# A change to a kernel

A Trainium2 kernel in raw Bass. Each change is traced through the code before it is run; then its result is given, and at the end why.

## The inputs

From the reference program:

~~~python
kernel_name = 'mk_adaln_d1_jaxref_r4_8c4886'
_drawn_inputs = setup_inputs
def setup_inputs(seed: int=0):
    np.random.seed(seed)
    _w = jnp.asarray
    def _L0_attn_setup():
        import jax, jax.numpy as jnp
        import numpy as np
        B, S, D = (4, 512, 256)
        key = jax.random.key(seed)
        k1, k2 = jax.random.split(key)
        x = jax.random.normal(k1, (B, S, D), dtype=jnp.float32)
        W = jax.random.normal(k2, (2 * D, D), dtype=jnp.float32) * 0.02
        return {'x': x, 'W': W}
    _L0_attn_in = _L0_attn_setup()
    def _L0_ffn_setup():
        import jax, jax.numpy as jnp
        import numpy as np
        H = 256
        I = 128
        E = 32
        TOP_K = 6
        N_GROUP = 8
        TOPK_GROUP = 4
        SCALE = 2.5
        N_SHARED = 2
        SI = I * N_SHARED
        B, S = (2, 256)
        key = jax.random.key(seed)
        ks = jax.random.split(key, 8)
        x = jax.random.normal(ks[0], (B, S, H), jnp.float32)
        gate_weight = jax.random.normal(ks[1], (E, H), jnp.float32) * 0.02
        e_score_correction_bias = jax.random.normal(ks[2], (E,), jnp.float32) * 0.01
        experts_gate_up = jax.random.normal(ks[3], (E, 2 * I, H), jnp.float32) * 0.02
        experts_down = jax.random.normal(ks[4], (E, H, I), jnp.float32) * 0.02
        shared_gate_w = jax.random.normal(ks[5], (SI, H), jnp.float32) * 0.02
        shared_up_w = jax.random.normal(ks[6], (SI, H), jnp.float32) * 0.02
        shared_down_w = jax.random.normal(ks[7], (H, SI), jnp.float32) * 0.02
        return {'x': x, 'gate_weight': gate_weight, 'e_score_correction_bias': e_score_correction_bias, 'experts_gate_up': experts_gate_up, 'experts_down': experts_down, 'shared_gate_w': shared_gate_w, 'shared_up_w': shared_up_w, 'shared_down_w': shared_down_w}
    _L0_ffn_in = _L0_ffn_setup()
    _L0_c = _w((lambda *s: np.random.randn(*s).astype(np.float32) * 0.05)(8, 256))
    _L0_wmod = _w((lambda *s: np.random.randn(*s).astype(np.float32) * 0.05)(256, 6 * 256) * 256 ** (-0.5))
    _d = {'L0_attn_x': _L0_attn_in['x'], 'L0_attn_W': _L0_attn_in['W'], 'L0_ffn_gate_weight': _L0_ffn_in['gate_weight'], 'L0_ffn_e_score_correction_bias': _L0_ffn_in['e_score_correction_bias'], 'L0_ffn_experts_gate_up': _L0_ffn_in['experts_gate_up'], 'L0_ffn_experts_down': _L0_ffn_in['experts_down'], 'L0_ffn_shared_gate_w': _L0_ffn_in['shared_gate_w'], 'L0_ffn_shared_up_w': _L0_ffn_in['shared_up_w'], 'L0_ffn_shared_down_w': _L0_ffn_in['shared_down_w'], 'L0_c': _L0_c, 'L0_wmod': _L0_wmod}
    _x0 = _d['L0_attn_x']
    _d['L0_attn_x'] = jax.random.normal(jax.random.fold_in(jax.random.key(seed), 1), (8, 512, 256), dtype=_x0.dtype)
    del _x0
    return _d
def setup_inputs(seed=0):
    import zlib
    import numpy as np
    out = dict(_drawn_inputs(seed))
    spreads = {}
    factors = {'L0_ffn_gate_weight': 8.0,
     'L0_ffn_e_score_correction_bias': 8.0,
     'L0_ffn_experts_gate_up': 8.0,
     'L0_ffn_experts_down': 8.0,
     'L0_ffn_shared_gate_w': 8.0,
     'L0_ffn_shared_up_w': 8.0,
     'L0_ffn_shared_down_w': 8.0}
    for name, (base, spread) in spreads.items():
        noise = np.random.default_rng([zlib.crc32(name.encode()), seed]).standard_normal(out[name].shape)
        drawn = base * np.exp(spread * noise) if base else spread * noise
        out[name] = jnp.asarray(drawn.astype(out[name].dtype))
    for name, factor in factors.items():
        out[name] = (out[name] * factor).astype(out[name].dtype)
    return out
~~~

## The kernel

This version passes the check below. Parts that the changes do not touch are left out, as marked.

~~~python
from contextlib import ExitStack
import concourse.bass as bass
from concourse import mybir
P = 128
ALU = mybir.AluOpType
ACT = mybir.ActivationFunctionType
AX = mybir.AxisListType
F32 = mybir.dt.float32
BF16 = mybir.dt.bfloat16
I32 = mybir.dt.int32
U32 = mybir.dt.uint32
I16 = mybir.dt.int16
LN_EPS = 1e-5
MIN_GATE = 0.25
MASKED = -1e30
NO_VALUE, CHOSEN = -3e38, -2e38
N_GROUP, TOPK_GROUP, TOP_K, ROUTE_SCALE = 8, 4, 6, 2.5
SA, CA, GA, SB, CB, GB = range(6)
# ... lines 19 to 25 stand in the diff
    E = gateT.shape[1]
    I = dnT.shape[1]
    SI = sdnT.shape[0]
    KD = D // P
    KI = SI // P
    NT = S // P
    T = B * S
    NM = 6 * D
    EG = E // N_GROUP
    CAP = T + P
    ROWS = E * CAP + P
    DEST, WEIGHT, ROW = D, D + E // 2, D + E // 2 + E
    BLOCKS = T * TOP_K // P + E
    NH = -(-BLOCKS // P)
# ... lines 40 to 46 stand in the diff
    FIRST_SUM = 16
    HALF_TURNS = NT // TILES
    SUMMED = (BLOCKS // XG - FIRST_SUM) // HALF_TURNS
    assert NH == 2 and E == PADS * (FULL // XG - PAD_TURN) and E == 1 << 5 and P == 1 << 7
    assert all(done_by(b) <= XG * (FIRST_SUM + HALF_TURNS * b - 2) for b in range(SUMMED))
    assert FIRST_SUM + HALF_TURNS * SUMMED == BLOCKS // XG and FULL < XG * FIRST_SUM
    with ExitStack() as ctx:
        def sb(name, shape, dt=F32):
            return ctx.enter_context(nc.sbuf_tensor(name, shape, dt))
        def sem(name):
            return ctx.enter_context(nc.semaphore(name))
        xs = sb("xs", [P, B * NT, D])
        gu_s = sb("gu_s", [P, KD, E, 2 * I])
        dn_s = sb("dn_s", [P, E, D])
        shared = sb("shared", [P, KD * 2 * SI + KI * D])
        sgu_s = shared[:, 0:KD * 2 * SI].rearrange("p (k n) -> p k n", k=KD)
        sdn_s = shared[:, KD * 2 * SI:].rearrange("p (k n) -> p k n", k=KI)
        gb_all = sb("gb_all", [P, B, D])
# ... lines 65 to 69 left out
        before = sb("before", [P, N_GROUP, N_GROUP])
# ... lines 71 to 86 left out
        probs = [early(S) for p in (0, 1)]
# ... lines 88 to 94 left out
        ga_all = sb("ga_all", [P, B, D])
        pad = sb("pad", [P, ROW])
        st = sb("st", [P, 2 * NT, 6])
        mv = sb("mv", [P, 2 * NT, 2])
        shift = sb("shift", [P, 2 * NT])
        modT = sb("modT", [P, 4, KD, B])
# ... lines 101 to 107 stand in the diff
        h2T = sb("h2T", [P, KD, S])
        negmax = sb("negmax", [P, NT])
# ... lines 110 to 116 stand in the diff
            "p (t g o) -> p t g o", t=NT, g=N_GROUP)
        by_experts = lambda at: routing[:, at:at + NT * E].rearrange("p (t e) -> p t e", t=NT)
        cgt, ceq = by_pairs(0), by_pairs(256)
        sfc, scores, weight, place_of, chosen_so_far = (by_experts(512 + NT * E * n) for n in range(5))
        gs = sb("gs", [P, NT, N_GROUP])
# ... lines 122 to 127 left out
        pos = [sb(f"pos{p}", [P, NT, TOP_K], I32) for p in (0, 1)]
        tsum = sb("tsum", [P, NT])
        ENTRIES = B * E
        count_i = routing[:, 0:ENTRIES + E].bitcast(I32).rearrange("p (b e) -> p b e", e=E)
        cum = routing[:, 0:ENTRIES]
        count = routing[:, 288:288 + ENTRIES + E].rearrange("p (b e) -> p b e", e=E)
        pick = routing[:, 288:288 + ENTRIES + 1]
        number = routing[:, 576:576 + ENTRIES]
        ahead = routing[:, 832:832 + ENTRIES]
        hit = ahead
        first = routing[:, 1088:1088 + ENTRIES + 1]
# ... lines 139 to 146 left out
        base_i = sb("base_i", [P, E], I32)
        expert_row = ga_all[0:1, 0, 0:NH * P].bitcast(I32)
        start_row = ga_all[0:1, 1, 0:NH * P].bitcast(I32)
        hT_row, KT_row = (buf[:].rearrange("p k s -> p (k s)") for buf in (hT, KT))
        values_row = V[:, 2:NT, :].rearrange("p t d -> p (t d)")
# ... lines 152 to 159 stand in the diff
        hs = [h2T[:, 0, P * (n + 2):P * (n + 3)] for n in (0, 1)]
        hsT = [h2T[:, 1, P * n:P * (n + 1)] for n in (0, 1)]
        dest = [sb(f"place{n}", [P, 1], I32) for n in range(XG)]
        wmod_s = gu_s[:, 0, 0:KD * NM // (2 * I), :].rearrange("p a n -> p (a n)").rearrange(
            "p (k n) -> p k n", k=KD)
        gate_dram = nc.dram_tensor("gate_dram", [2, B, D], F32)
        sorted_dram = nc.dram_tensor("sorted_dram", [ROWS, ROW], F32)
        y_dram = nc.dram_tensor("y_dram", [T * TOP_K, D], F32)
# ... lines 168 to 170 left out
        MODT = {SA: 0, CA: 1, SB: 2, CB: 3}
# ... lines 172 to 243 left out
        xg_loaded = [sem(f"xg_loaded{n}") for n in range(XG)]
# ... lines 245 to 248 left out
        hs_ready = sem("hs_ready")
        hs_turned = sem("hs_turned")
        hsT_ready = sem("hsT_ready")
        y_mm = sem("y_mm")
# ... lines 253 to 261 stand in the diff
        tile_gated = sem("tile_gated")
        rows_summed = sem("rows_summed")
        paired = sem("paired")
        summed = sem("summed")
        gated = sem("gated")
        out_ready = sem("out_ready")
        out_stored = sem("out_stored")
        waits_apart = sem("waits_apart")
        def apart(eng):
            eng.sem_inc(waits_apart, 1)
# ... lines 272 to 294 left out
        def run_blocks(eng, stages, skew, head, begin_turn=None, later=None, between=None, in_turn=None):
            deep = max(skew)
            nothing = lambda *at: None
            begin_turn, later, between, in_turn = (f or nothing for f in (begin_turn, later, between, in_turn))
            def one(r, q, k):
                for stage, s in zip(stages, skew):
                    if isinstance(r, int) and not 0 <= r - s < BLOCKS:
                        continue
                    stage(r - s, q + (k - s) // XG, (k - s) % XG, k - s)
            for q in range(head):
                begin_turn(q)
                for k in range(XG):
                    one(XG * q + k, q, k)
                    between(XG * q + k)
            with eng.Fori(head, FULL // XG) as q:
                begin_turn(q)
                for k in range(XG):
                    one(XG * q + k, q, k)
            later()
            with eng.Fori(FULL // XG, FIRST_SUM) as q:
                begin_turn(q)
                for k in range(XG):
                    one(XG * q + k, q, k)
            with eng.Fori(0, SUMMED) as b:
                for half in range(HALF_TURNS):
                    q = HALF_TURNS * b + (FIRST_SUM + half)
                    begin_turn(q)
                    for k in range(XG):
                        one(XG * q + k, q, k)
                        in_turn(b, half, k)
            if deep:
                begin_turn(BLOCKS // XG)
            for r in range(BLOCKS, BLOCKS + deep):
# ... lines 328 to 345 stand in the diff
            eng.dma_start(out.rearrange("b s d -> (b s) d")[bass.ds(n * P, P), :], tile_of(xs, 0, n)
                          ).then_inc(out_stored, 16)
        block = ctx.enter_context(nc.Block())
        @block.sync
        def _(sp):
# ... lines 351 to 353 left out
            for b in range(2):
                sp.dma_start(xs[:, NT * b:NT * (b + 1), :],
# ... lines 356 to 364 left out
            sp.dma_start(ga_all[:], gate_dram[0].partition_broadcast(P)).then_inc(ga_loaded, 16)
            for b in range(2, B):
                sp.dma_start(xs[:, NT * b:NT * (b + 1), :],
                             x[b].rearrange("(t p) d -> p t d", p=P)).then_inc(x_rest_loaded, 16)
            sp.dma_start(gb_all[:], gate_dram[1].partition_broadcast(P)).then_inc(gb_loaded, 16)
# ... lines 370 to 374 left out
            down_weights = lambda some: sp.dma_start(dn_s[:, some, :], dnT[some].rearrange("e p n -> p e n")
# ... lines 376 to 382 left out
            for p in (0, 1):
                sp.wait_ge(scattered[p], 16 * NT * TOP_K * (LEVELS // 2))
# ... lines 385 to 388 left out
            def first_rows_of_turn(q):
                _, regs = nc.values_load_multi_w_load_instructions(
                    start_row[0:1, bass.ds(q * XG, XG)], (mybir.EngineType.SP,), min_val=0, max_val=ROWS - P)
                first_row.update(enumerate(regs))
                if isinstance(q, int) and q < PAD_TURN:
                    return
                if pads_left:
                    sp.wait_ge(base_ready, 1)
                    _, last_rows = nc.values_load_multi_w_load_instructions(
                        base_i[0:1, bass.ds(PADS * (q - PAD_TURN), PADS)], (mybir.EngineType.SP,), min_val=0,
                        max_val=ROWS - P)
                    for row in last_rows:
                        sp.dma_start(sorted_dram[bass.ds(row, P), :], pad[:]).then_inc(padded, 16)
            def load_rows(i, q, n, at):
                if isinstance(i, int) and i == 6:
                    sp.wait_ge(attended, NT * B)
                if isinstance(i, int) and i == 7:
                    sp.wait_ge(share_hidden, KI * B)
                if not (isinstance(i, int) and i < XG):
                    sp.wait_ge(xg_turned, i - XG + 1)
                    apart(sp)
                    sp.wait_ge(hs_ready, i - XG + 1)
                    apart(sp)
                sp.dma_start(xg[n], sorted_dram[bass.ds(first_row[at], P), :]).then_inc(xg_loaded[n], 16)
            def last_rows_and_table():
                pads_left.clear()
                sp.wait_ge(padded, 16 * (E + 1))
                for p in (0, 1):
# ... lines 417 to 433 stand in the diff
                sp.dma_start(yt[k], outputs_of(LEFT + k)).then_inc(y_loaded[k], 16)
            sp.wait_ge(out_stored, 16 * B * NT)
        @block.gpsimd
        def _(pool):
# ... lines 438 to 448 left out
            g.iota(dest0[:], [[(P - 1) * TOP_K, NT]], base=0, channel_multiplier=TOP_K, **iota)
# ... lines 450 to 462 left out
            def scatter(b, p, tiles, columns=range(TOP_K)):
# ... lines 464 to 467 left out
                for t in tiles:
                    for j in columns:
                        g.indirect_dma_start(
                            out=sorted_dram[:, :], out_offset=bass.IndirectOffsetOnAxis(
                                ap=pos[p][:, t, j:j + 1].bitcast(U32), axis=0),
                            in_=rows[p][:, t, :], in_offset=None).then_inc(scattered[p], 16)
            def front(b, m, p):
                pass
            def attention(b, m, p, late, more):
                if not (isinstance(b, int) and b < 2):
                    scatter(b - 2, p, LATER)
                if late:
# ... lines 480 to 483 left out
            LAST_AT = {PIECES_AT + c * 5 // 2: c for c in range(NT * TOP_K)}
            assert max(LAST_AT) < FULL - 2 * XG
            def scatter_outputs(i, q, n, at):
# ... lines 487 to 490 left out
                g.indirect_dma_start(
                    out=y_dram[:, :], out_offset=bass.IndirectOffsetOnAxis(ap=dest[n][:, 0:1].bitcast(U32), axis=0),
                    in_=yb[n], in_offset=None, bounds_check=T * TOP_K - 1, oob_is_err=False
                    ).then_inc(y_scattered[n], 16)
                if isinstance(i, int) and i in LAST_AT:
                    c = LAST_AT[i]
                    scatter(B - 1, (B - 1) % 2, [c // TOP_K], [c % TOP_K])
            run_blocks(pool, [scatter_outputs], [0], FULL // XG - 1)
        @block.tensor
        def _(pe):
# ... lines 501 to 523 left out
            for j, n in enumerate((GA, GB)):
# ... lines 525 to 550 left out
            def back(source, bank_of, tiles):
                for t in tiles:
                    for k in range(KD):
                        at = D * (t % 2) + P * k
# ... lines 555 to 562 left out
            def share(b, c, to=2):
                if c == 0:
                    pe.wait_ge(V_ready, 2 * (b + 1) + 2 if not (isinstance(b, int) and b == B - 1) else 2 * B)
                elif to == 2:
                    pe.wait_ge(share_hidden, KI * b + c)
                for n in range(2):
                    for k in range(KD):
                        last = mm(bank[to + n][:], sgu_s[:, k, SI * n + P * c:SI * n + P * (c + 1)], h2T[:, k, :],
                                  start=(k == 0), stop=(k == KD - 1))
                last.then_inc(share_mm, 1)
# ... lines 573 to 576 left out
            def share_out(b):
                pe.wait_ge(share_hidden, KI * b + KI)
# ... lines 579 to 592 left out
            def turn_table(bank_of, columns):
                for c in columns:
                    for j, values in enumerate((table_e, table_r)):
                        at = P * (j * len(columns) + c - columns[0])
# ... lines 597 to 605 left out
            def attention(b, m, p, late, more):
# ... lines 607 to 644 left out
                if late:
                    pe.wait_ge(share_hidden, KI * b)
# ... lines 647 to 653 left out
                if late:
# ... lines 655 to 683 left out
            share(B - 1, 0)
            pe.wait_ge(o_scaled, NT * B)
            share(B - 1, 1, to=4)
# ... lines 687 to 691 left out
            expert_reg = [pe.alloc_register(f"expert{n}") for n in range(XG)]
            def load_expert(i, q, n, at):
                pe.reg_load(expert_reg[n], expert_row[0:1, bass.ds(i, 1)])
            def turn_rows(i, q, n, at):
# ... lines 696 to 700 left out
            def up(i, q, n, at):
                e = pe.snap(expert_reg[n], min_val=0, max_val=E - 1)
                pe.wait_ge(xgT_ready, i + 1)
                if isinstance(i, int) and i == 0:
                    pe.wait_ge(share_hidden, KI * (B - 1) + 1)
                for k in range(KD):
                    last = mm(bank[2 + n % 2][:, 0:2 * I], xgT[n % 2][:, P * k:P * (k + 1)],
                              gu_s[:, k, bass.ds(e, 1), :].rearrange("p a n -> p (a n)"), start=(k == 0),
                              stop=(k == KD - 1))
                last.then_inc(gu_mm, 1)
            def turn_hidden(i, q, n, at):
                pe.wait_ge(hs_ready, i + 1)
                if isinstance(i, int) and i == 0:
                    pe.wait_ge(share_hidden, KI * B)
                if not (isinstance(i, int) and i <= TABLE_TURNED):
                    pe.wait_ge(table_loaded, 2)
                nc.tensor.transpose(bank[4 + n % 2][:, 0:P], hs[n % 2], ident[:]).then_inc(hs_turned, 1)
                if isinstance(i, int) and i == TABLE_TURNED:
# ... lines 719 to 721 left out
            def down(i, q, n, at):
                e = pe.snap(expert_reg[n], min_val=0, max_val=E - 1)
# ... lines 724 to 727 left out
                if isinstance(i, int) and i == RANKS_AT:
                    rank_of(B - 1, rest[:, 0:NT * E], rest[:, NT * E:NT * E + E])
                if isinstance(i, int) and i == RANKS_AT + 2:
                    pe.wait_ge(rank_read, B)
                if isinstance(i, int) and 2 <= i - PIECES_AT < NT + 2:
                    pe.wait_ge(piece_gated, i - PIECES_AT - 1)
                if isinstance(i, int) and 0 <= i - PIECES_AT < NT:
# ... lines 735 to 741 stand in the diff
                for j in range(PE_ROWS):
                    last = mm(bank[k][:, 0:D], ident[:], y_row[k][j], start=(j == 0), stop=(j == PE_ROWS - 1))
                last.then_inc(rows_summed, 1)
            run_tiles(pe, [sum_rows])
        @block.scalar
        def _(act):
# ... lines 748 to 751 left out
            def normal(b, slot, ready):
                for t in range(NT):
                    a(normal_x[:, t, :], tile_of(xs, b, t), ACT.Identity, bias=shift[:, slot + t:slot + t + 1],
# ... lines 755 to 769 left out
            def return_h(b, p):
                if not (isinstance(b, int) and b < 2):
                    act.wait_ge(o_scaled, NT * (b - 1))
                for c, n in enumerate((6, 7)):
                    act.wait_ge(h_returned, 2 * b + c + 1)
                    copy(h[p][:, 2 * c:2 * c + 2, :].rearrange("p a d -> p (a d)"), bank[n][:]).then_inc(h_ready, 1)
            def return_rows(b, p, m):
                if not (isinstance(b, int) and b < 2):
                    act.wait_ge(scattered[p], 16 * NT * TOP_K * m)
                for c in range(2):
                    act.wait_ge(rows_returned, 2 * b + c + 1)
                    copy(rows[p][:, 2 * c:2 * c + 2, 0:D], bank[c][:].rearrange("p (a d) -> p a d", a=2)
                         ).then_inc(h2_ready, 1)
            def modulate(out, source, b, k, scale, offset):
                one = lambda n: modT[:, MODT[n], k, bass.ds(b, 1)]
                return a(out, source, ACT.Identity, bias=one(offset), scale=one(scale))
# ... lines 786 to 802 left out
            def share(b, c, to=2):
                if to != 2:
                    act.wait_ge(share_hidden, KI * b + c)
                act.wait_ge(share_mm, KI * b + c + 1)
                a(th[:], bank[to][:], ACT.Tanh, scale=0.5).then_inc(tanh_ready, 1)
            def attention(b, m, p, late, more):
# ... lines 809 to 822 left out
                if late:
                    share(b - 1, 0)
                copy_turned(0)
                exps(2)
                if late:
                    share(b - 1, 1)
# ... lines 829 to 852 left out
            share(B - 1, 0)
            share(B - 1, 1, to=4)
            def copy_rows(i, q, n, at):
# ... lines 856 to 859 left out
            def silu(i, q, n, at):
# ... lines 861 to 864 left out
            def copy_hidden(i, q, n, at):
# ... lines 866 to 869 left out
            def copy_out(i, q, n, at):
                act.wait_ge(y_mm, i + 1)
                if not (isinstance(i, int) and i < XG):
                    act.wait_ge(y_scattered[n], 16 * q)
                apart(act)
                copy(yb[n], bank[6 + n % 2][:, 0:D]).then_inc(y_ready, 1)
            def store_sums(b, half, k):
                if k == XG - 1:
                    for j in range(TILES):
# ... lines 879 to 885 stand in the diff
                store_tile(act, n)
            run_tiles(act, [store])
        @block.vector
        def _(dve):
# ... lines 890 to 892 left out
            link(v.tensor_scalar(sig_c[:], sig_c[:], 1.0, None, ALU.add))
            link(v.reciprocal(sig_c[:], sig_c[:]))
            v.tensor_tensor(silu_c[:], sig_c[:], cT_s[:], ALU.mult).then_inc(silu_c_steps, 1)
            dve.wait_ge(consts_ready, 1)
            STAT_STEPS = 5 + 3 * NEWTON
            def sums(b, tiles):
                for t in tiles:
                    last = v.bn_stats(st[:, t, :], tile_of(xs, b, t))
                return last
            def statistics(k, elements, tiles=range(NT)):
# ... lines 903 to 913 left out
                link(v.tensor_scalar(var, mv[:, 0:n, 1], LN_EPS, None, ALU.add))
                link(v.tensor_scalar(rs_i[:, 0:n], var.bitcast(I32), 1, None, ALU.logical_shift_right))
                link(v.tensor_scalar(y.bitcast(I32), rs_i[:, 0:n], -1.0, float(RSQRT_SEED), ALU.mult, ALU.add))
                for step in range(NEWTON):
                    link(v.tensor_tensor(rs_a[:, 0:n], y, y, ALU.mult))
                    link(v.scalar_tensor_tensor(out=rs_b[:, 0:n], in0=rs_a[:, 0:n], scalar=-0.5, in1=var,
                                                op0=ALU.mult, op1=ALU.mult))
                    link(v.scalar_tensor_tensor(out=y, in0=rs_b[:, 0:n], scalar=1.5, in1=y,
                                                op0=ALU.add, op1=ALU.mult))
                assert link.done[0] == STAT_STEPS, link.done
                v.scalar_tensor_tensor(out=shift[:, 0:n], in0=mv[:, 0:n, 0], scalar=-1.0, in1=y, op0=ALU.mult,
                                       op1=ALU.mult).then_inc(stats_ready, 1)
            def sum_ahead(b):
                for t in range(NT):
                    last = v.bn_stats(st[:, NT + t, :], tile_of(xs, b, t))
                last.then_inc(sums_ahead, 1)
            def turned_modulation(half):
                dve.wait_ge(modT_mm, half + 1)
                v.tensor_copy(modT[:, 2 * half], modT_bank[half][:, 0])
                v.tensor_scalar(modT[:, 2 * half + 1], modT_bank[half][:, 1], 1.0, None, ALU.add
                                ).then_inc(modT_ready, 1)
            def front(b, m, p):
# ... lines 936 to 938 left out
                link(v.tensor_scalar(sign, gate_bank[0:B, :], 0.0, 2.0, ALU.is_ge, ALU.mult))
                link(v.scalar_tensor_tensor(out=gates, in0=sign, scalar=1.0, in1=gate_bank[0:B, :], op0=ALU.subtract,
                                            op1=ALU.mult))
                link(v.tensor_scalar(gates, gates, MIN_GATE, None, ALU.max))
                v.scalar_tensor_tensor(out=gates, in0=sign, scalar=1.0, in1=gates, op0=ALU.subtract, op1=ALU.mult
                                       ).then_inc(gates_ready, 1)
            CHOOSE = 9
            def choose_groups(b, between=None):
                link = chain(dve, choose_steps, CHOOSE * b)
                dve.wait_ge(esig_ready, b + 1)
                link(v.tensor_scalar(esig[:], esig[:], 1.0, None, ALU.add))
                link(v.reciprocal(scores[:], esig[:]))
                link(v.tensor_tensor(sfc[:], scores[:], bias_s[:].to_broadcast([P, NT, E]), ALU.add))
                if between:
                    between()
                link(v.tensor_reduce(gs[:], sfc[:].rearrange("p t (g e) -> p t g e", e=EG), AX.X, ALU.max))
                pairs = [P, NT, N_GROUP, N_GROUP]
                other = gs[:].rearrange("p t (a o) -> p t a o", a=1).to_broadcast(pairs)
                this = gs[:].rearrange("p t (g a) -> p t g a", a=1).to_broadcast(pairs)
                v.tensor_tensor(cgt, other, this, ALU.is_gt)
                link(v.tensor_tensor(ceq, other, this, ALU.is_equal))
                link(v.tensor_tensor(ceq, ceq, before[:].rearrange("p (a g) o -> p a g o", a=1).to_broadcast(pairs),
                                     ALU.mult))
                link(v.tensor_tensor(cgt, cgt, ceq, ALU.add))
                link(v.tensor_reduce(rank[:], cgt, AX.X, ALU.add))
                link(v.tensor_scalar(rank[:], rank[:], float(TOPK_GROUP), None, ALU.is_lt))
                assert link.done[0] == CHOOSE, link.done
                v.tensor_tensor(masked[:, :, 0:E].rearrange("p t (g e) -> p t g e", e=EG),
                                sfc[:].rearrange("p t (g e) -> p t g e", e=EG),
                                rank[:].rearrange("p t (g a) -> p t g a", a=1)
                                .to_broadcast([P, NT, N_GROUP, EG]), ALU.mult).then_inc(sel_steps, 1)
            SELECT = 4
            def choose_experts(b, p):
                dve.wait_ge(sel_steps, SELECT * b + 1)
                apart(dve)
                for t in range(NT):
                    last = v.max(m8[:, t, :], masked[:, t, :])
                last.then_inc(sel_steps, 1)
                dve.wait_ge(sel_steps, SELECT * b + 2)
                v.memset(m8[:, :, TOP_K:8], NO_VALUE).then_inc(sel_steps, 1)
                dve.wait_ge(sel_steps, SELECT * b + 3)
                apart(dve)
                for t in range(NT):
                    last = v.match_replace(struck[:, t, :], m8[:, t, :], masked[:, t, :], CHOSEN)
                last.then_inc(sel_steps, 1)
                dve.wait_ge(sel_steps, SELECT * b + 4)
                v.tensor_scalar(sel[:], struck[:, :, 0:E], CHOSEN, None, ALU.is_equal).then_inc(sel_ready, 1)
# ... lines 986 to 992 left out
            def place(b, p):
# ... lines 994 to 1015 left out
                v.tensor_scalar(pos[p][:], p8[:, :, 0:TOP_K], -1.0, None, ALU.add).then_inc(pos_ready, 1)
            def share(b, c, to=2):
                dve.wait_ge(tanh_ready, KI * b + c + 1)
                if c == 0 and not (isinstance(b, int) and b == 0):
                    dve.wait_ge(share_added, b)
                    apart(dve)
                v.scalar_tensor_tensor(out=th[:], in0=th[:], scalar=1.0, in1=bank[to][:], op0=ALU.add, op1=ALU.mult
                                       ).then_inc(share_steps, 1)
                dve.wait_ge(share_steps, KI * b + c + 1)
                v.scalar_tensor_tensor(out=sh[:, c, :], in0=th[:], scalar=0.5, in1=bank[to + 1][:], op0=ALU.mult,
                                       op1=ALU.mult).then_inc(share_hidden, 1)
# ... lines 1027 to 1033 left out
            def add_share(b):
                dve.wait_ge(share_gated, b + 1)
                apart(dve)
                for c in range(NT // 2):
                    two = xs[:, bass.ds(NT * b + 2 * c, 2), :]
# ... lines 1039 to 1080 left out
            def write_column(piece, column):
# ... lines 1082 to 1086 left out
                table_link(v.scalar_tensor_tensor(out=table_e[:, column:column + 1], in0=level_f[:], scalar=-float(E),
                                                  in1=slot[:, 0:1], op0=ALU.mult, op1=ALU.add))
            def first_table():
# ... lines 1090 to 1099 left out
                dve.sem_inc(table_ready, 1)
            def take_table(turn, bank_of, columns, start, stop):
                dve.wait_ge(table_turned, turn)
                for j, row in enumerate((expert_row, start_row)):
                    at = P * j * len(columns)
                    last = v.tensor_copy(row[:, start:stop], bank_of[0:1, at:at + stop - start])
                last.then_inc(table_loaded, 1)
            def attention(b, m, p, late, more):
# ... lines 1108 to 1112 left out
                def output(i):
# ... lines 1114 to 1118 left out
                    v.scalar_tensor_tensor(out=t1, in0=attended_in(i)[:, 0:D], scalar=rinv[:, i:i + 1], in1=h[p][:, i, :],
                                           op0=ALU.mult, op1=ALU.add).then_inc(o_scaled, 1)
                    dve.wait_ge(o_scaled, NT * b + i + 1)
                    steps(v.tensor_tensor(t2[i % 2], t1, tile_of(ga_all, 0, b), ALU.mult))
                    v.tensor_tensor(tile_of(xs, b, i), tile_of(xs, b, i), t2[i % 2], ALU.add).then_inc(x2_ready, 1)
                if late:
                    choose_groups(b - 1)
                    share(b - 1, 0)
                    choose_experts(b - 1, 1 - p)
# ... lines 1128 to 1135 left out
                if late:
                    share(b - 1, 1)
                row_max(b, 3)
                output(1)
                if late:
# ... lines 1141 to 1159 left out
                if late:
# ... lines 1161 to 1163 left out
                if late:
# ... lines 1165 to 1170 left out
                if late:
# ... lines 1172 to 1174 left out
            for q in (0, 1):
                dve.wait_ge(x_loaded[q], 16)
                apart(dve)
            sum_ahead(1)
# ... lines 1179 to 1195 stand in the diff
                    dve.wait_ge(y_scattered[n], 16 * q)
                    apart(dve)
# ... lines 1198 to 1204 stand in the diff
                apart(dve)
                v.scalar_tensor_tensor(out=hs[n % 2], in0=sg[n % 2], scalar=xg[n][:, bass.ds(WEIGHT + e, 1)],
                                       in1=bank[2 + n % 2][:, I:2 * I], op0=ALU.mult, op1=ALU.mult).then_inc(hs_ready, 1)
            def gate_piece(t):
                dve.wait_ge(share_down, B + t)
                dve.wait_ge(y_ready, PIECES_AT + t + 1)
                dve.wait_ge(share_added, B - 1 + t)
                v.tensor_tensor(piece, bank[6 + (PIECES_AT + t) % 2][:, D:2 * D], gb_all[:, B - 1, :], ALU.mult
                                ).then_inc(piece_gated, 1)
                dve.wait_ge(piece_gated, t + 1)
                tile = xs[:, NT * (B - 1) + t, :]
                v.tensor_tensor(tile, tile, piece, ALU.add).then_inc(share_added, 1)
            def second_table(step):
                if step == 0:
                    count_rows(B, P - 1)
                elif step == 1:
                    count_blocks(B)
                elif step == 2:
                    table_link(v.tensor_tensor(count[:], count[:], per_level(in_first, B + 1), ALU.max))
                elif step == 3:
                    new_blocks(B)
                elif step == 4:
                    first_of(B)
                elif step == 5:
                    table_link(v.memset(first[:, ENTRIES:ENTRIES + 1], float(E * CAP)))
                    find_entry(ENTRIES, 0)
                elif step == 6:
                    find_row(ENTRIES + 1)
                elif step == 7:
                    write_column(0, 1)
                elif step == 8:
                    find_entry(ENTRIES, 1)
                elif step == 9:
                    find_row(ENTRIES + 1)
                elif step == 10:
# ... lines 1240 to 1310 stand in the diff
            def add_sum(n, k):
                dve.wait_ge(rows_summed, k + 1)
                dve.wait_ge(paired, k + 1)
                v.tensor_tensor(y_row[k][4], bank[k][:, 0:D], y_row[k][4], ALU.add).then_inc(summed, 1)
            def gate(n, k):
                dve.wait_ge(summed, k + 1)
                v.tensor_tensor(y_row[k][5], y_row[k][4], gb_all[:, n // NT, :], ALU.mult).then_inc(gated, 1)
            def add_x(n, k):
                dve.wait_ge(gated, k + 1)
                v.tensor_tensor(xs[:, n, :], xs[:, n, :], y_row[k][5], ALU.add).then_inc(out_ready, 1)
            run_tiles(dve, [pair, add_sum, gate, add_x])
# ... lines 1322 to 1342 left out
~~~

## The check

Each version is built for the chip and then run in the instruction-level simulator with its race detector on. The run must end, and the outputs must be finite and agree with the reference within bounds. A version can fail by a data race, a semaphore race, a deadlock, NaN or inf, wrong values, a read of memory that it has not written, or a refusal by the build. The simulator fills memory that was never written with NaN and refuses most reads of bytes that still belong to an earlier tile. The race detector takes semaphore waits and drains, with what follows from them, as order. Queue order serves between TensorE's matmuls and transposes, except in the row-tile case below; on another engine it does not order a compute instruction's write after an earlier compute instruction's read, whatever the distance. It also counts as data races, when nothing orders them, two engines on one PSUM bank and 32-partition quadrant, reads included; two matmuls from different row tiles of one tiling mode into one bank and quadrant; and two Pool instructions in which different Q7 cores both read or both write the same 16 partitions, the cores being counted from each operand's start partition. A wait on an engine's compute instruction covers its earlier compute instructions. Most reads of SBUF or PSUM bytes last written under another tensor's name are refused, padding included.

## Change 1, to the kernel above

~~~diff
--- before.py
+++ after.py
@@ -19,7 +19,6 @@
 RSQRT_SEED = 0x5F3759DF
 NEWTON = 3
 XG = 8
-YT = 8
 PE_ROWS = 4
 def build_adaln_block(nc, x, wT, gateT, bias, guT, dnT, sguT, sdnT, cT, wmod, out):
     B, S, D = x.shape
@@ -40,7 +39,7 @@
     LEVELS = B - 2
     FULL = (LEVELS * S * TOP_K - E * (P - 1)) // P // XG * XG - 4 * XG
     HEAD, PAD_TURN, PADS = 4, 2, 4
-    TABLE_AT, TABLE_TURNED = 13, 29
+    TABLE_AT, TABLE_TURNED = 13, 27
     RANKS_AT, PIECES_AT = 1, 5
     done_by = lambda b: max(FULL + E, (b + 1) * S * TOP_K // P + E)
     TILES = 2
@@ -101,7 +100,9 @@
         rs_v, rs_y, rs_a, rs_b = (sb(f"rs_{n}", [P, 2 * NT]) for n in "vyab")
         rs_i = sb("rs_i", [P, 2 * NT], I32)
         h = [sb(f"h{p}", [P, NT, D]) for p in (0, 1)]
-        rows = [sb(f"rows{p}", [P, NT, ROW]) for p in (0, 1)]
+        late = sb("late", [P, 2 * NT * ROW + KI * S])
+        rows = [late[:, NT * ROW * p:NT * ROW * (p + 1)].rearrange("p (t r) -> p t r", t=NT) for p in (0, 1)]
+        sh = late[:, 2 * NT * ROW:].rearrange("p (k s) -> p k s", k=KI)
         hT = sb("hT", [P, KD, S])
         KT = sb("KT", [P, KD, S])
         V = sb("V", [P, NT, D])
@@ -110,7 +111,6 @@
         rowsum = sb("rowsum", [P, NT])
         rinv = sb("rinv", [P, NT])
         th = sb("th", [P, S])
-        sh = sb("sh", [P, KI, S])
         esig = sb("esig", [P, NT, E])
         routing = sb("routing", [P, 1346])
         by_pairs = lambda at: routing[:, at:at + NT * N_GROUP * N_GROUP].rearrange(
@@ -152,8 +152,7 @@
         xg = [hT_row[:, ROW * n:ROW * (n + 1)] for n in range(3)] + [KT_row[:, ROW * n:ROW * (n + 1)] for n in range(3)] + \
              [values_row[:, 0:ROW], th[:, 0:ROW]]
         piece = h2T[:, 1, S - D:S]
-        row_bufs = [rows[0][:].rearrange("p t r -> p (t r)")[:, D * j:D * (j + 1)] for j in range(TILES)]
-        total = row_bufs
+        total = [routing[:, D * j:D * (j + 1)] for j in range(NT)]
         yb = [h[n // NT][:, n % NT, :] for n in range(XG)]
         xgT = [V[:, n, :] for n in (0, 1)]
         sg = [h2T[:, 0, P * n:P * (n + 1)] for n in (0, 1)]
@@ -253,9 +252,8 @@
         dest_ready = sem("dest_ready")
         y_ready = sem("y_ready")
         y_scattered = [sem(f"y_scattered{n}") for n in range(XG)]
-        y_loaded = [sem(f"y_loaded{k}") for k in range(YT)]
-        tile_loaded = [sem(f"tile_loaded{j}") for j in range(TILES)]
-        tile_free = [sem(f"tile_free{j}") for j in range(TILES)]
+        y_loaded = [sem(f"y_loaded{k}") for k in range(NT)]
+        tile_loaded = [sem(f"tile_loaded{j}") for j in range(NT)]
         tile_halved = sem("tile_halved")
         tile_paired = sem("tile_paired")
         tile_summed = sem("tile_summed")
@@ -328,18 +326,21 @@
                 one(r, BLOCKS // XG, r - BLOCKS)
         def tile_of(buf, b, i):
             return buf[:, bass.ds(NT * b + i, 1), :].rearrange("p a d -> p (a d)")
+        YT = NT
         yt_place = gu_s[:].rearrange("p k e n -> p (k e n)")
         yt = [yt_place[:, TOP_K * D * k:TOP_K * D * (k + 1)] for k in range(YT)]
         y_row = [[t[:, D * j:D * (j + 1)] for j in range(TOP_K)] for t in yt]
-        LEFT = NT * SUMMED
-        assert B * NT - LEFT == YT
+        LEFT = NT * (SUMMED + 1)
+        assert SUMMED == B - 2 and YT == B * NT - LEFT
         def run_tiles(eng, stages):
             for k in range(YT + len(stages) - 1):
                 for s, stage in enumerate(stages):
                     if 0 <= k - s < YT:
                         stage(LEFT + k - s, k - s)
-        yt_early = [shared[:], ga_all[:, 2:8, :].rearrange("p b d -> p (b d)")]
-        assert TOP_K * D == KD * 2 * SI + KI * D and B >= 8
+        ROWS_OF = TOP_K * D
+        yt_early = [shared[:], ga_all[:, 2:8, :].rearrange("p b d -> p (b d)"), late[:, 0:ROWS_OF],
+                    late[:, ROWS_OF:2 * ROWS_OF]]
+        assert ROWS_OF == KD * 2 * SI + KI * D and B >= 8 and 2 * ROWS_OF <= 2 * NT * ROW + KI * S
         def outputs_of(n):
             return y_dram[bass.ds(n * (P * TOP_K), P * TOP_K), :].rearrange("(p j) d -> p (j d)", j=TOP_K)
         def store_tile(eng, n):
@@ -417,17 +418,21 @@
                     sp.wait_ge(scattered[p], 16 * NT * TOP_K * (B // 2))
                 sp.wait_ge(table_loaded, 2)
             def load_tile(b, half, k):
-                if k not in (3, 6):
+                if k != 1:
                     return
-                j = (3, 6).index(k)
-                if j == 0:
-                    for n in range(XG):
-                        sp.wait_ge(y_scattered[n], 16 * (HALF_TURNS * b + half + FIRST_SUM - 2))
-                        apart(sp)
-                sp.wait_ge(tile_free[j], HALF_TURNS * b + half + 1)
-                apart(sp)
-                sp.dma_start(yt_early[j], outputs_of(NT * b + TILES * half + j)).then_inc(tile_loaded[j], 16)
+                for n in range(XG):
+                    sp.wait_ge(y_scattered[n], 16 * (HALF_TURNS * b + half + FIRST_SUM - 2))
+                    apart(sp)
+                for j in range(TILES * half, TILES * (half + 1)):
+                    sp.wait_ge(tile_summed, NT * b + j + 1)
+                    apart(sp)
+                    sp.dma_start(yt_early[j], outputs_of(NT * b + j)).then_inc(tile_loaded[j], 16)
             run_blocks(sp, [load_rows], [0], PAD_TURN, first_rows_of_turn, last_rows_and_table, in_turn=load_tile)
+            for n in range(XG):
+                sp.wait_ge(y_scattered[n], 16 * (done_by(SUMMED) // XG))
+            for j in range(NT):
+                sp.wait_ge(tile_summed, NT * SUMMED + j + 1)
+                sp.dma_start(yt_early[j], outputs_of(NT * SUMMED + j)).then_inc(tile_loaded[j], 16)
             for n in range(XG):
                 sp.wait_ge(y_scattered[n], 16 * (BLOCKS // XG))
             for k in range(YT):
@@ -735,7 +740,7 @@
                     share_tile(i - PIECES_AT, rest).then_inc(share_down, 1)
                 mm(bank[6 + n % 2][:, 0:D], hsT[n % 2], dn_s[:, bass.ds(e, 1), :].rearrange("p a n -> p (a n)"),
                    start=True, stop=True).then_inc(y_mm, 1)
-            run_blocks(pe, [turn_rows, up, load_expert, turn_hidden, down], [0, 1, 0, 2, 3], HEAD,
+            run_blocks(pe, [turn_rows, turn_hidden, up, load_expert, down], [0, 3, 1, 0, 3], HEAD,
                        later=lambda: pe.wait_ge(table_loaded, 2))
             def sum_rows(n, k):
                 pe.wait_ge(y_loaded[k], 16)
@@ -879,7 +884,10 @@
                         act.wait_ge(out_ready, NT * b + (TILES * half + j + 1))
                         apart(act)
                         store_tile(act, NT * b + (TILES * half + j))
-            run_blocks(act, [copy_rows, silu, copy_hidden, copy_out], [0, 1, 2, 3], 1, in_turn=store_sums)
+            run_blocks(act, [copy_rows, silu, copy_hidden, copy_out], [0, 1, 3, 3], 1, in_turn=store_sums)
+            for j in range(NT):
+                act.wait_ge(out_ready, NT * SUMMED + j + 1)
+                store_tile(act, NT * SUMMED + j)
             def store(n, k):
                 act.wait_ge(out_ready, n + 1)
                 apart(act)
@@ -1179,17 +1187,20 @@
             statistics(0, [0, 1])
             turned_modulation(0)
             run_batches(dve, front, attention)
-            choose_groups(B - 1, lambda: share(B - 1, 0))
+            choose_groups(B - 1)
+            choose_experts(B - 1, (B - 1) % 2)
+            share(B - 1, 0)
             share(B - 1, 1, to=4)
-            choose_experts(B - 1, (B - 1) % 2)
             dve.wait_ge(table_loaded, 1)
-            for j in range(TILES):
-                dve.sem_inc(tile_free[j], 1)
-            expert_reg = [dve.alloc_register(f"dve_expert{n}") for n in range(XG)]
-            def load_expert(i, q, n, at):
-                dve.reg_load(expert_reg[n], expert_row[0:1, bass.ds(i, 1)])
+            dve.sem_inc(tile_summed, NT)
+            expert = {}
+            def experts_of_turn(q):
+                _, regs = nc.values_load_multi_w_load_instructions(
+                    expert_row[0:1, bass.ds(q * XG, XG)], (mybir.EngineType.DVE,), min_val=0, max_val=E - 1,
+                    skip_runtime_bounds_check_because="an entry's number modulo E")
+                expert.update(enumerate(regs))
             def read_dest(i, q, n, at):
-                e = dve.snap(expert_reg[n], min_val=0, max_val=E - 1)
+                e = dve.snap(expert[n], min_val=0, max_val=E - 1)
                 dve.wait_ge(xg_loaded[n], 16 * (q + 1))
                 apart(dve)
                 if not (isinstance(i, int) and i < XG):
@@ -1198,7 +1209,7 @@
                 v.tensor_scalar(dest[n][:], xg[n][:, DEST:WEIGHT].bitcast(I16)[:, bass.ds(e, 1)], -1.0, None, ALU.add
                                 ).then_inc(dest_ready, 1)
             def hidden(i, q, n, at):
-                e = dve.snap(expert_reg[n], min_val=0, max_val=E - 1)
+                e = dve.snap(expert[n], min_val=0, max_val=E - 1)
                 dve.wait_ge(silu_ready, i + 1)
                 if not (isinstance(i, int) and i < 2):
                     dve.wait_ge(hs_turned, i - 1)
@@ -1240,71 +1251,73 @@
                     write_column(1, 2)
                     dve.sem_inc(table_ready, 1)
             def last_batch(r):
-                if r == RANKS_AT + 3:
+                if r == RANKS_AT + 2:
                     rest = bank[6 + RANKS_AT % 2][:, D:2 * D]
                     dve.wait_ge(y_ready, RANKS_AT + 1)
                     read_ranks(B - 1, rest[:, 0:NT * E], rest[:, NT * E:NT * E + E])
                     dve.wait_ge(rank_read, B)
                     v.tensor_copy(base_i[:], hist[:, B, :]).then_inc(base_ready, 1)
-                elif r == RANKS_AT + 4:
+                elif r == RANKS_AT + 3:
                     place(B - 1, (B - 1) % 2)
-                elif 0 <= r - PIECES_AT - 4 < NT:
-                    gate_piece(r - PIECES_AT - 4)
+                elif 0 <= r - PIECES_AT - 3 < NT:
+                    gate_piece(r - PIECES_AT - 3)
                 elif r >= TABLE_AT:
                     second_table(r - TABLE_AT)
-                if r == TABLE_TURNED + 2:
+                if r == TABLE_TURNED + 1:
                     take_table(2, bank[4 + (TABLE_TURNED + 1) % 2], range(1, NH + 1), FULL, BLOCKS)
+            def halve(b, j):
+                dve.wait_ge(tile_loaded[j], 16 * (b + 1))
+                apart(dve)
+                some = TOP_K // 2 * D
+                v.tensor_tensor(yt_early[j][:, 0:some], yt_early[j][:, 0:some], yt_early[j][:, some:2 * some], ALU.add
+                                ).then_inc(tile_halved, 1)
+            def pair_up(b, j):
+                dve.wait_ge(tile_halved, NT * b + j + 1)
+                apart(dve)
+                v.tensor_tensor(yt_early[j][:, 0:D], yt_early[j][:, 0:D], yt_early[j][:, D:2 * D], ALU.add
+                                ).then_inc(tile_paired, 1)
+            def finish(b, j):
+                dve.wait_ge(tile_paired, NT * b + j + 1)
+                apart(dve)
+                v.tensor_tensor(total[j], yt_early[j][:, 0:D], yt_early[j][:, 2 * D:3 * D], ALU.add
+                                ).then_inc(tile_summed, 1)
+            def gate_tile(b, j):
+                dve.wait_ge(tile_summed, NT * (b + 1) + j + 1)
+                apart(dve)
+                v.tensor_tensor(total[j], total[j], tile_of(gb_all, 0, b), ALU.mult).then_inc(tile_gated, 1)
+            def add_tile(b, j):
+                dve.wait_ge(tile_gated, NT * b + j + 1)
+                apart(dve)
+                tile = tile_of(xs, 0, NT * b + j)
+                v.tensor_tensor(tile, tile, total[j], ALU.add).then_inc(out_ready, 1)
             def sum_tiles(b, half, k):
-                def halve(j):
-                    dve.wait_ge(tile_loaded[j], 16 * (HALF_TURNS * b + half + 1))
-                    apart(dve)
-                    some = TOP_K // 2 * D
-                    v.tensor_tensor(yt_early[j][:, 0:some], yt_early[j][:, 0:some], yt_early[j][:, some:2 * some], ALU.add
-                                    ).then_inc(tile_halved, 1)
-                def pair(j):
-                    dve.wait_ge(tile_halved, NT * b + (TILES * half + j + 1))
-                    apart(dve)
-                    v.tensor_tensor(yt_early[j][:, 0:D], yt_early[j][:, 0:D], yt_early[j][:, D:2 * D], ALU.add
-                                    ).then_inc(tile_paired, 1)
-                def finish(j):
-                    dve.wait_ge(tile_paired, NT * b + (TILES * half + j + 1))
-                    apart(dve)
-                    v.tensor_tensor(total[j], yt_early[j][:, 0:D], yt_early[j][:, 2 * D:3 * D], ALU.add
-                                    ).then_inc(tile_summed, 1)
-                    dve.sem_inc(tile_free[j], 1)
-                def gate(j):
-                    dve.wait_ge(tile_summed, NT * b + (TILES * half + j + 1))
-                    apart(dve)
-                    v.tensor_tensor(total[j], total[j], tile_of(gb_all, 0, b), ALU.mult).then_inc(tile_gated, 1)
-                def add_x(j):
-                    dve.wait_ge(tile_gated, NT * b + (TILES * half + j + 1))
-                    apart(dve)
-                    tile = tile_of(xs, 0, NT * b + (TILES * half + j))
-                    v.tensor_tensor(tile, tile, total[j], ALU.add).then_inc(out_ready, 1)
+                one, two = TILES * half, TILES * half + 1
                 if k == 0:
-                    halve(0)
+                    halve(b, one)
                 elif k == 1:
-                    pair(0)
-                    finish(0)
+                    pair_up(b, one)
+                    finish(b, one)
                 elif k == 2:
-                    halve(1)
+                    halve(b, two)
                 elif k == 3:
-                    gate(0)
-                    pair(1)
+                    gate_tile(b, one)
+                    pair_up(b, two)
                 elif k == 4:
-                    add_x(0)
-                    finish(1)
+                    add_tile(b, one)
+                    finish(b, two)
                 elif k == 5:
-                    gate(1)
+                    gate_tile(b, two)
                 elif k == 6:
-                    add_x(1)
+                    add_tile(b, two)
             def second_table_there():
                 dve.wait_ge(table_loaded, 2)
                 dve.wait_ge(share_added, B - 1 + NT)
                 for p in (0, 1):
                     dve.wait_ge(scattered[p], 16 * NT * TOP_K * (B // 2))
-            run_blocks(dve, [load_expert, read_dest, hidden], [1, 1, 1], HEAD, later=second_table_there,
-                       between=last_batch, in_turn=sum_tiles)
+            run_blocks(dve, [read_dest, hidden], [0, 0], HEAD, experts_of_turn, second_table_there, last_batch, sum_tiles)
+            for step in (halve, pair_up, finish, gate_tile, add_tile):
+                for j in range(NT):
+                    step(SUMMED, j)
             def pair(n, k):
                 dve.wait_ge(y_loaded[k], 16)
                 v.tensor_tensor(y_row[k][4], y_row[k][4], y_row[k][5], ALU.add).then_inc(paired, 1)
~~~

### Trace

1. The diff, hunk by hunk.
 - `YT = 8` leaves the module; `TABLE_TURNED` goes 29 → 27.
 - `rows[0]`, `rows[1]` and `sh` become slices of one tensor `late`.
 - `total` moves from `rows[0]` to `routing[:, D*j:D*(j+1)]`, four slices.
 - `y_loaded` and `tile_loaded` have NT members; `tile_free` is gone.
 - `YT = NT`, `LEFT = NT*(SUMMED+1)`, and `yt_early` gets four buffers, two of them in `late`.
 - SP loads both tiles of a half turn at k=1, then four tiles of batch SUMMED after the blocks.
 - PE stages are reordered with skews [0,3,1,0,3]; ACT skews become [0,1,3,3], with four stores added after the blocks.
 - DVE: `choose_experts` goes before both shares, `sem_inc(tile_summed, NT)` is added, experts are loaded once per turn, skews are 0, the ranks, `place` and the pieces in `last_batch` come one position earlier, and batch SUMMED is summed after the blocks.

2. Constants. B=8, S=512, NT=4, D=256, E=32, ROW=304, BLOCKS=224 (28 turns), FULL=80, HALF_TURNS=2, SUMMED=(28-16)//2=6. `SUMMED == B - 2` holds; LEFT=28 and YT=32-28=4 hold. `late` has 2·4·304+2·512=3456 words against 2·1536=3072 needed. `total` ends at 1024 of 1346 words. `late` equals the sum of the tensors it replaces, so SBUF does not grow.

3. Does a load into `yt_early[2]` or `[3]` overwrite live `rows` or `sh`? Buffer 3 covers words 1536 to 3071, which is part of `rows[1]` and `sh` from 2432. The first such load is at b=0, half=1, turn 17. SP has passed `sp.wait_ge(scattered[p], 16 * NT * TOP_K * (B // 2))`, so the row scatters have landed. The last piece reading `sh` is at down(8), PIECES_AT+3. SP also waits for `y_scattered[n]` ≥ 16·15, which follows ACT's copies, which follow `y_mm` of far later downs on PE; a wait on an engine's compute instruction covers its earlier compute instructions. This closes. Every name there is `late`, so no foreign-tensor read arises. The parameter `late` of `attention` shadows the tensor only inside that function, and the printed uses inside it are the flag.

4. Does the count of `tile_summed` fit? DVE adds 4 first, then 1 per `finish`, in order j=0,1,2,3. SP for b=0 needs 1 to 4: met by the 4. For b=1, j=0 it needs 5, which is `finish(0,0)`, the last read of `yt_early[0]`. For b=6, j=3 it needs 28 = 4+24. `gate_tile(0,0)` needs 5 and `gate_tile(6,3)` needs 32 = 4+28. The first increment precedes all the `finish` instructions on the same engine, so no wait has two sources. Halved and paired counts run to 28 with `NT*b+j+1`, in both the loop and the tail. `tile_loaded[j]` reaches 16·7=112, as `halve(6,j)` asks.

5. `total` in `routing`: who else uses it? The choosing and table work is issued by DVE before the sum loops. `finish` waits on DVE's own `tile_paired`, which covers all earlier DVE instructions, and `second_table_there` waits `table_loaded` 2. `finish(b+1,j)` after `add_tile(b,j)` is covered the same way. `add_tile` waits `tile_gated`. Closed.

6. Can the k=1 load deadlock with `halve(b, one)` at k=0? In turn q SP reaches position 8q+1 after `hs_ready` ≥ 8q-6 and `xg_turned` ≥ 8q-6, both behind DVE position 8q. It then needs `y_scattered` for turns below q-2 and `finish` of turn q-2 for its own buffers. ACT's stop at k=7 of turn q-1 needs `out_ready` from DVE's k=6 of that turn, already passed. In turn q, DVE k=6 needs silu(8q+6), which ACT issues at position 8q+7 before `in_turn`. No cycle.

7. Is the data in y_dram complete? Tail: done_by(6)=max(112,200)=200 and 200//8=25 turns, so the wait is 16·25=400 on each n. Loop, b=5: 8·24=192 ≥ 176. Both suffice.

8. PE order at position r: turn_rows(r), turn_hidden(r-3), up(r-1), load_expert(r), down(r-3). Does up(i) overwrite bank 2+i%2 while hidden(i-2) reads it? At position i+1, turn_hidden(i-2) comes first and waits `hs_ready` ≥ i-1, which is hidden(i-2). Closed. For `sg`, silu(i) follows up(i) if it waits for `gu_mm` (its lines are left out), and so hidden(i-2). `hs` is guarded by `dve.wait_ge(hs_turned, i - 1)`: turn_hidden(i-2) at position i+1 needs only `hs_ready` i-1, so there is no cycle with hidden(i).

9. ACT at position r: copy_rows(r), silu(r-1), copy_hidden(r-3), copy_out(r-3). silu(r-1) needs up(r-1), ahead of down(r-3) on PE. down(r-3) needs the hidden copy, which ACT makes before copy_out waits `y_mm`. `hsT` reuse: copy_hidden(i) at i+3 follows copy_out(i-2) at i+1, which waited `y_mm` ≥ i-1. turn_hidden(i) at PE position i+3 follows down(i-2) at i+1, whose waits are in lines left out. The tail depth stays 3.

10. DVE with skew 0. `read_dest(i)` and `hidden(i)` use `expert[n]` with n=k, loaded at the start of the same turn, so no value crosses a back edge. Turn 10 reads row 80 onward only after `later()` waits `table_loaded` 2; turns 0 to 9 read the first table. max(skew)=0 gives no extra turn past 28. SP's reuse of xg[n] waits `hs_ready` i-7, covering both DVE reads. SP already uses the same load helper; how `snap` treats its result, and the bounds-check argument, belong to the builder.

11. `last_batch`. At r=3 it waits `y_ready` 2, copy_out(1) at ACT position 4; PE position 4 needs hidden(1) and up(3), nothing later from DVE. down(3), next into bank 7, waits `rank_read` B. `gate_piece(0)` at r=8 needs down(5) at PE position 8; down(7) waits `piece_gated` 1 at position 10, and hidden(8) needs up(8) at position 9. `gate_piece(3)` at r=11 precedes down(10), which asks for 4. Tables start at r=13 and `table_ready` comes at r=23.

12. `TABLE_TURNED`=27: turn_hidden(27) is at PE position 30, still an int in the head of 32. The table goes to bank 4+28%2=4; `take_table` at DVE r=28 names the same bank. It follows hidden(28), which needs up(28) at position 29. PE reaches position 30's turn_hidden(27) needing `hs_ready` 28, already given. No cycle and no bank race. Had up(29) preceded turn_hidden(27), it would still not need hidden(29).

13. `choose_experts(B-1)` before the shares waits only on DVE's own `sel_steps`. ACT and PE wait for the shares through `share_hidden`, later but still coming. First writes: up(0) waits `share_hidden` 15, turn_hidden(0) waits 16.

14. Ends. Stores: 24+4+4=32, matching `16 * B * NT`. ACT's tail asks for `out_ready` 25 to 28 from `add_tile(6,j)`, and `run_tiles` asks for 29 to 32. `yt[k]` in `gu_s` loads after all 28 turns have scattered. PE sums in banks 0 to 3 after `y_loaded`.

15. Weighing. No fault was found. The riskiest new access is the load over `rows[1]` and `sh`, closed by the `scattered` and `y_scattered` waits on SP. The PE bank reuse closes on turn_hidden's `hs_ready` wait preceding up. What remains is builder acceptance of the per-turn expert values, plus lines left out. The forecast is a pass.

Verdict before the run: it passes the check (chance of passing: 84 in 100).

### Result

The version passed the check. It also gave the right result on a Trainium2 chip.

## Why change 1 passed

A near version failed with a data race:

~~~text
RaceCondition: Single-core race (core 0)
WRITE(late) without proper synchronization with prior op READ(late) which is DVE instruction #1387, but this WRITE is only synchronized with DVE instructions through #1386. The current op is SDMA packets on HWDGE queue of SP (qSPDynamicHW) engines 0,1,2,3,4,5,6,7,8,9,10,11,12,13,14,15 (#308 on engine 0).
Prior Instruction I-10657 : DVE TensorTensor out=[dt.float32@routing_set+512:[[1346, 128], [1, 256]]] in=[dt.float32@late_set:[[3456, 128], [1, 256]], dt.float32@late_set+512:[[3456, 128], [1, 256]]] op=AluOpType.add  update:S[tile_summed]++1
[cut]
~~~

From that version to this one:

~~~diff
--- before.py
+++ after.py
@@ -255,5 +255,4 @@
         y_loaded = [sem(f"y_loaded{k}") for k in range(NT)]
         tile_loaded = [sem(f"tile_loaded{j}") for j in range(NT)]
-        tile_free = [sem(f"tile_free{j}") for j in range(NT)]
         tile_halved = sem("tile_halved")
         tile_paired = sem("tile_paired")
@@ -426,5 +425,5 @@
                     apart(sp)
                 for j in range(TILES * half, TILES * (half + 1)):
-                    sp.wait_ge(tile_free[j], b + 1)
+                    sp.wait_ge(tile_summed, NT * b + j + 1)
                     apart(sp)
                     sp.dma_start(yt_early[j], outputs_of(NT * b + j)).then_inc(tile_loaded[j], 16)
@@ -433,5 +432,5 @@
                 sp.wait_ge(y_scattered[n], 16 * (done_by(SUMMED) // XG))
             for j in range(NT):
-                sp.wait_ge(tile_free[j], SUMMED + 1)
+                sp.wait_ge(tile_summed, NT * SUMMED + j + 1)
                 sp.dma_start(yt_early[j], outputs_of(NT * SUMMED + j)).then_inc(tile_loaded[j], 16)
             for n in range(XG):
@@ -1194,6 +1193,5 @@
             share(B - 1, 1, to=4)
             dve.wait_ge(table_loaded, 1)
-            for j in range(NT):
-                dve.sem_inc(tile_free[j], 1)
+            dve.sem_inc(tile_summed, NT)
             expert = {}
             def experts_of_turn(q):
@@ -1284,7 +1282,6 @@
                 v.tensor_tensor(total[j], yt_early[j][:, 0:D], yt_early[j][:, 2 * D:3 * D], ALU.add
                                 ).then_inc(tile_summed, 1)
-                dve.sem_inc(tile_free[j], 1)
             def gate_tile(b, j):
-                dve.wait_ge(tile_summed, NT * b + j + 1)
+                dve.wait_ge(tile_summed, NT * (b + 1) + j + 1)
                 apart(dve)
                 v.tensor_tensor(total[j], total[j], tile_of(gb_all, 0, b), ALU.mult).then_inc(tile_gated, 1)
~~~

The easiest place to break is the reload of `yt_early[j]` after the block loops. The kernel holds because `finish` is the last reader of that buffer, and its `tensor_tensor` itself carries `.then_inc(tile_summed, 1)`. SP waits `tile_summed` ≥ `NT * SUMMED + j + 1`: for j=2 that is 27 = 4 + 23, reached by `finish(5, 2)`.

In the near version SP waited `tile_free[j]`, raised by a bare `dve.sem_inc(tile_free[j], 1)` after the add. The message names that add: it writes `routing_set+512`, which is `total[2]`, and reads `late_set`, which is `yt_early[2]`. The DMA was ordered only through #1386, likely the `pair_up` that `finish` waits for, and not the add, #1387.

The deciding rule follows the PSUM skill page: an increment run by the sequencer, with no wait or drain to cover the compute before it, is no completion signal; one attached to the engine instruction is. The message agrees.

The batch index is not printed; the tail is likely. There SP's last `hs_ready` wait is 216, `hidden(215)`, while `finish(5, 2)` follows at position 217. In the old kernel the same bare increment was protected by `sp.wait_ge(hs_ready, i - XG + 1)`: its loads at k=3 and k=6 waited for DVE work issued after `finish` at k=1 and k=4 of the turn before.

The trace in hindsight. The forecast was right. Step 4 decided it: it ties each SP wait to the `finish` that reads the buffer last, with 5 for b=1, j=0 and 28 = 4+24 for b=6, j=3, and both recount correctly. It did not say that the increment sits on the add itself, and step 15 named the load over `rows[1]` and `sh` as riskiest instead. Step 9 rested partly on left-out waits, as did the `sg` part of step 8; step 10 left the per-turn expert values to the builder. The pass settles builder acceptance and shows no race there in the simulator; the chip run gave the right result.

To carry over. When a buffer reload moves out of a loop, check that the semaphore freeing the buffer is incremented by its last reader itself. A bare `sem_inc` behind that reader is safe only while a drain, or another wait such as the one on `hs_ready`, covers the reader's completion.
